# A change to a kernel

A Trainium2 kernel in raw Bass. Each change is traced through the code before it is run; then its result is given, and at the end why.

## The inputs

From the reference program:

~~~python
kernel_name = 'mk_seq_preln_d2_jaxref_r8_2b5cf1'
~~~

The reference program's inputs, by name, type and shape:

~~~text
L0_attn_x: float32 [1, 2048, 128]
L0_attn_wq: float32 [128, 1024]
L0_attn_wk: float32 [128, 1024]
L0_attn_wv: float32 [128, 1024]
L0_attn_wo: float32 [1024, 128]
L0_attn_ws1: float32 [128, 32]
L0_attn_bs1: float32 [32]
L0_attn_ws2: float32 [32, 1]
L0_attn_bs2: float32 [1]
L0_ffn_q_proj_w: float32 [128, 128]
L0_ffn_router_w: float32 [48, 128]
L0_ffn_aux_keys: float32 [512, 128]
L0_ffn_aux_values: float32 [512, 128]
L0_ffn_reliability_mask: float32 [512]
L0_ffn_unc_w1: float32 [32, 128]
L0_ffn_unc_b1: float32 [32]
L0_ffn_unc_w2: float32 [1, 32]
L0_ffn_unc_b2: float32 [1]
L0_ffn_gate_w1: float32 []
L0_ffn_gate_bias: float32 []
L1_attn_Wq: float32 [128, 128]
L1_attn_bq: float32 [128]
L1_attn_Wk: float32 [128, 128]
L1_attn_bk: float32 [128]
L1_attn_Wv: float32 [128, 128]
L1_attn_bv: float32 [128]
L1_attn_Wo: float32 [128, 128]
L1_attn_bo: float32 [128]
L1_ffn_alpha: float32 []
L1_ffn_w_gate: float32 [128, 8]
L1_ffn_b_gate: float32 [8]
L1_ffn_W1m: float32 [128, 512]
L1_ffn_b1m: float32 [512]
L1_ffn_W2m: float32 [512, 128]
L1_ffn_b2m: float32 [128]
L1_ffn_W1e: float32 [8, 128, 512]
L1_ffn_b1e: float32 [8, 512]
L1_ffn_W2e: float32 [8, 512, 128]
L1_ffn_b2e: float32 [8, 128]
~~~

## The kernel

This version passes the check below. Parts that the changes do not touch are left out, as marked.

~~~python
from contextlib import ExitStack
import numpy as np
import concourse.bass as bass
from concourse import mybir
F32 = mybir.dt.float32
BF16 = mybir.dt.bfloat16
F32R = mybir.dt.float32r
U32 = mybir.dt.uint32
ACT = mybir.ActivationFunctionType
ALU = mybir.AluOpType
AX_X = mybir.AxisListType.X
P = 128
N = 2048
D = 128
NT = N // P
BANK = 512
NC = N // BANK
TPB = BANK // P
EPS = 1e-5
H0, HD0, G0 = 16, 64, 32
PAIRS = H0 // 2
WL = P + G0
F32_LOW = -3.4028234663852886e38
MASKED = -1e30
RD, NKEY, UH = 48, 512, 32
# ... lines 26 to 29 left out
HALFP = P // 2
VCOLS = 32
HID, NE = 512, 8
HT = HID // P
# ... lines 34 to 40 stand in the diff
        rstd_ready = ctx.enter_context(nc.semaphore(f"{tag}_rstd_ready"))
# ... lines 42 to 48 stand in the diff
        FILLERS = 6
# ... lines 50 to 62 stand in the diff
                own = slice(half * HALF, (half + 1) * HALF)
                dve.wait_ge(variance_steps, steps)
                for t in range(half * HALF, (half + 1) * HALF):
                    nc.vector.bn_aggr(m.moments[:, t * 2:t * 2 + 2], m.stats[:, t * 6:t * 6 + 6]).then_inc(variance_steps, 1)
                dve.wait_ge(variance_steps, steps + HALF)
                nc.vector.tensor_scalar(m.rstd[:, own], mv[:, own, 1], EPS, None, ALU.add).then_inc(variance_steps, 1)
            def invert(half):
                own = slice(half * HALF, (half + 1) * HALF)
                dve.wait_ge(std_ready, half + 1)
                nc.vector.reciprocal(m.rstd[:, own], m.std[:, own]).then_inc(rstd_ready, 1)
            def normalise(half):
                dve.wait_ge(rstd_ready, half + 1)
                for t in range(half * HALF, (half + 1) * HALF):
                    if t % TPB != POOL_TILE:
                        nc.vector.tensor_scalar(m.xn[:, t * D:(t + 1) * D], m.x[:, t * D:(t + 1) * D],
                                                mv[:, t, 0:1], m.rstd[:, t:t + 1], ALU.subtract, ALU.mult).then_inc(xn_ready, 1)
# ... lines 79 to 87 left out
        def _(pool):
            for t in range(POOL_TILE, NT, TPB):
                pool.wait_ge(rstd_ready, t // HALF + 1)
                nc.gpsimd.tensor_scalar(m.xn[:, t * D:(t + 1) * D], m.x[:, t * D:(t + 1) * D],
                                        mv[:, t, 0:1], m.rstd[:, t:t + 1], ALU.subtract, ALU.mult).then_inc(xn_pool_ready, 1)
        @block.scalar
        def _(act):
            for half in range(2):
                own = slice(half * HALF, (half + 1) * HALF)
                act.wait_ge(variance_steps, (2 * HALF + 1, 4 * HALF + 2)[half])
                nc.scalar.activation(m.std[:, own], m.rstd[:, own], ACT.Sqrt).then_inc(std_ready, 1)
            for c in range(NC):
                act.wait_ge(turned, c + 1)
                nc.scalar.activation(m.xnT[:, c * BANK:(c + 1) * BANK], m.psum[:, c, :], ACT.Copy)
        @block.tensor
        def _(pe):
            def keep_clock():
                nc.tensor.matmul(m.psum[:, NC, 0:P], m.ident[:, :], m.ones[:, :], start=True, stop=True)
            for step in range(2, 3 * HALF, 2):
                pe.wait_ge(variance_steps, step)
                keep_clock()
            for _ in range(FILLERS):
                keep_clock()
            for c in range(NC):
                pe.wait_ge(xn_ready, (TPB - 1) * (c + 1))
                pe.wait_ge(xn_pool_ready, c + 1)
                for i in range(TPB):
                    t = TPB * c + i
                    mm = nc.tensor.transpose(m.psum[:, c, i * P:(i + 1) * P], m.xn[:, t * D:(t + 1) * D], m.ident[:, :])
                mm.then_inc(turned, 1)
def setup_block(nc, m, a):
# ... lines 119 to 135 stand in the diff
            nc.gpsimd.memset(m.identb[:, :], 0.0).then_inc(zeroed, 1)
            nc.gpsimd.memset(m.split_ident[:, :, :], 0.0).then_inc(zeroed, 1)
# ... lines 138 to 147 stand in the diff
                                    base=0, pattern=[[-1, P]], channel_multiplier=1).then_inc(patterned, 1)
            for part in range(2):
                for g0 in (0, P // 2):
                    rows = slice(g0, g0 + P // 2)
                    pool.wait_ge(patterned, 2 + 2 * (2 * part + g0 // (P // 2)))
                    i, w = m.split_ident[rows, part, :], m.split_mask[rows, part, :]
# ... lines 154 to 157 left out
def attn0_block(nc, m, a, loads):
    SCALE = HD0 ** -0.5
    TW = 3 * P
    with ExitStack() as ctx:
        def sb(name, shape, dt=F32):
# ... lines 163 to 176 stand in the diff
        pt = sb("pt", [P, 2, TW])
        oT = sb("oT", [P, 4, P])
        ws2r = sb("ws2r", [UH, P])
# ... lines 180 to 188 stand in the diff
        score_gelu = sem("score_gelu")
        score_ready = sem("score_ready")
        score_saved = sem("score_saved")
        low_ready = sem("low_ready")
        gtok_ready = sem("gtok_ready")
        q_ready, q_saved = sem("q_ready"), sem("q_saved")
        k_ready, k_saved = sem("k_ready"), sem("k_saved")
        v_ready, v_saved = sem("v_ready"), sem("v_saved")
        g_ready, g_saved = sem("g_ready"), sem("g_saved")
# ... lines 198 to 204 left out
        block = ctx.enter_context(nc.Block())
        ROUND = 2 * NT
# ... lines 207 to 214 stand in the diff
                return None
            return i // NT + 1, k // 3, "qkv"[k % 3]
        @block.sync
        def _(sp):
            def load_w(pair, b):
                for i, w in enumerate((a["L0_attn_wq"], a["L0_attn_wk"], a["L0_attn_wv"])):
# ... lines 221 to 229 stand in the diff
                for b in range(2):
                    sp.wait_ge(v_ready, r * 2 * NC + (b + 1) * NC)
                    load_w(r * 2 + (2 + b), b)
                for b in range(2):
                    sp.wait_ge(wo_done, r * ROUND + (b + 1) * NT)
                    load_wo(r * 2 + (2 + b), b)
# ... lines 236 to 247 stand in the diff
                if what == "v":
                    for i in range(TPB):
                        t = TPB * c + i
                        mm = nc.tensor.matmul(m.psum[:, bank, i * P:(i + 1) * P], m.xnT[:, t * P:(t + 1) * P],
                                              w_cur[:, b, 2, :], start=True, stop=True)
                    mm.then_inc(v_ready, 1)
                elif what == "q":
                    nc.tensor.matmul(m.psum[:, bank, :], w_cur[:, b, 0, :], m.xnT[:, c * BANK:(c + 1) * BANK],
# ... lines 256 to 259 left out
            def step(r, i, more=True):
                if i < ROUND or more:
                    b, s = i // NT % 2, i % NT
                    if s == 0:
                        pe.wait_ge(q_saved, r * 2 * NC + (i // NT + 1) * NC)
                        pe.wait_ge(k_saved, r * 2 * NC + (i // NT + 1) * NC)
                        pe.wait_ge(g_saved, r * 2 + i // NT + 1)
                    if i >= 2:
                        pe.wait_ge(exp_ready, r * ROUND + i - 1)
                    half = [slice(j * HD0, (j + 1) * HD0) for j in range(2)]
                    bank = S_B + i % 2 * 2
# ... lines 271 to 273 left out
                    for part in range(2):
                        for j in range(2):
                            mm = nc.tensor.matmul(m.psum[:, bank + j, 0:P], m.split_ident[half[j], part, :],
                                                  m.split_mask[half[j], part, :], start=False, stop=(part == 1))
                    mm.then_inc(scores_ready, 1)
                if job(i, more) and job(i, more)[1:] == (0, "q"):
# ... lines 280 to 286 stand in the diff
                    if w >= 1:
                        pe.wait_ge(pt_saved, r * ROUND + w)
                    for j in range(3):
                        mm = nc.tensor.transpose(m.psum[:, T_B, j * P:(j + 1) * P], pr[:, w % 4, j * P:(j + 1) * P],
                                                 m.ident[:, :])
                    mm.then_inc(pt_ready, 1)
                w = i - 3
                if 0 <= w < ROUND or (w >= ROUND and more):
# ... lines 295 to 302 left out
                    for j in range(2):
                        mm = nc.tensor.matmul(ob, vz[:, b, j, s, :], pt[:, w % 2, j * P:(j + 1) * P],
                                              start=False, stop=(j == 1))
                    mm.then_inc(o_ready, 1)
# ... lines 307 to 316 left out
                if job(i, more):
                    q, c, what = job(i, more)
                    if what == "q" and c == 0:
                        pe.wait_ge(g_saved, r * 2 + q + 1)
                    elif what == "q":
                        pe.wait_ge(v_saved, r * 2 * NC + q * NC + c)
                    elif what == "k":
                        pe.wait_ge(q_saved, r * 2 * NC + q * NC + c + 1)
                    else:
# ... lines 326 to 336 stand in the diff
                    pe.wait_ge(k_saved, c)
                project(0, c, "k", Y_B)
# ... lines 339 to 344 stand in the diff
                for i in range(LAG, ROUND + LAG):
                    step(r, i)
            for i in range(LAG, ROUND + LAG):
                step(LAST, i, more=False)
        @block.vector
        def _(dve):
            dve.sem_inc(y_added, 1)
# ... lines 352 to 368 stand in the diff
                    mm = nc.vector.tensor_copy(gv[j * G0:(j + 1) * G0, b, j * HD0:(j + 1) * HD0],
                                               gv_ps[j * G0:(j + 1) * G0, j * HD0:(j + 1) * HD0])
                mm.then_inc(g_saved, 1)
            def save_keys(r, q, c, bank):
                dve.wait_ge(k_ready, r * 2 * NC + q * NC + c + 1)
                nc.vector.tensor_copy(kx[:, q % 2, TPB * c:TPB * (c + 1), 0:P],
                                      m.psum[:, bank, :].rearrange("p (t k) -> p t k", t=TPB)).then_inc(k_saved, 1)
            def save_values(r, q, c, bank):
                dve.wait_ge(v_ready, r * 2 * NC + q * NC + c + 1)
                src = m.psum[:, bank, :].rearrange("p (t k) -> p t k", t=TPB)
                for j in range(2):
                    h = slice(j * HD0, (j + 1) * HD0)
                    mm = nc.vector.tensor_copy(vz[:, q % 2, j, TPB * c:TPB * (c + 1), h], src[:, :, h])
                mm.then_inc(v_saved, 1)
            def step(r, i, more=True):
                if job(i - 1, more):
# ... lines 385 to 387 left out
                    elif what == "v":
                        save_values(r, q, c, J_B)
                if i < ROUND or more:
# ... lines 391 to 393 left out
                    smw = m.psum[:, S_B + i % 2 * 2:S_B + i % 2 * 2 + 2, :]
                    nc.vector.tensor_reduce(nmax[:, i % 4, 0:2], smw[:, :, 0:P], AX_X, ALU.max, negate=True)
# ... lines 396 to 402 stand in the diff
                    nc.vector.reciprocal(rtotal[:, w % 4, :], total[:, w % 4, :]).then_inc(rtotal_ready, 1)
                w = i - 2
                if 0 <= w < ROUND or (w >= ROUND and more):
# ... lines 406 to 408 left out
                    nc.vector.tensor_copy(pt[:, w % 2, :], m.psum[:, T_B, 0:TW]).then_inc(pt_saved, 1)
                if i % TPB == TPB - 1 and i > LAG:
                    g = i // TPB - 1
                    dve.wait_ge(wo_done, r * ROUND + TPB * (g + 1))
# ... lines 413 to 423 stand in the diff
                for i in range(LAG, ROUND + LAG):
                    step(r, i)
            for i in range(LAG, ROUND + LAG):
                step(LAST, i, more=False)
# ... lines 428 to 434 stand in the diff
                                     ACT.Copy, scale=SCALE).then_inc(q_saved, 1)
            def step(r, i, more=True):
                if job(i - 1, more) and job(i - 1, more)[2] == "q":
                    save_queries(r, job(i - 1, more)[0], job(i - 1, more)[1])
                if i < ROUND or more:
# ... lines 440 to 442 left out
                    for j in range(2):
                        sc = m.psum[:, S_B + i % 2 * 2 + j, :]
                        nc.scalar.activation(pr[:, i % 4, j * P:(j + 1) * P], sc[:, 0:P], ACT.Exp,
                                             bias=nmax[:, i % 4, j:j + 1], accum_out=total[:, i % 4, j:j + 1])
                        mm = nc.scalar.activation(pr[:, i % 4, 2 * P + j * G0:2 * P + (j + 1) * G0],
                                                  sc[:, P:WL], ACT.Exp,
                                                  bias=nmax[:, i % 4, 2 + j:3 + j], accum_out=total[:, i % 4, 2 + j:3 + j])
                    mm.then_inc(exp_ready, 1)
                w = i - 3
                if 0 <= w < ROUND or (w >= ROUND and more):
                    act.wait_ge(o_ready, r * ROUND + w + 1)
                    nc.scalar.activation(oT[:, w % 4, :], m.psum[:, O_B, 0:P], ACT.Copy).then_inc(o_saved, 1)
# ... lines 455 to 461 left out
            for i in range(LAG, ROUND + LAG):
# ... lines 463 to 474 stand in the diff
                    for cols, r in ((slice(0, 2 * P), slice(0, 2)), (slice(2 * P, 2 * WL), slice(2, 4))):
                        prw = pr[:, w % 4, cols].rearrange("p (j c) -> p j c", j=2)
                        rb = rtotal[:, w % 4, r].rearrange("p (j o) -> p j o", o=1).broadcast_to(list(prw.shape))
                        mm = nc.gpsimd.tensor_tensor(prw, prw, rb, ALU.mult)
                    mm.then_inc(probs_ready, 1)
def memory_block(nc, m, a):
    REPLACED = -3e38
    REL_ROW = P // 2
    with ExitStack() as ctx:
        def sb(name, shape, dt=F32):
# ... lines 485 to 494 stand in the diff
        gate = sb("gate", [P, NT])
# ... lines 496 to 503 left out
        wsum = sb("wsum", [P, NT])
# ... lines 505 to 511 stand in the diff
        sigmoid_ready, gate_step, gate_ready = sem("sigmoid_ready"), sem("gate_step"), sem("gate_ready")
        stats_ready, var_ready, x_added = sem("m_stats_ready"), sem("m_var_ready"), sem("x_added")
# ... lines 514 to 517 left out
        block = ctx.enter_context(nc.Block())
# ... lines 519 to 549 stand in the diff
                    nc.tensor.matmul(m.psum[:, 6, 0:1], m.ones[:, :], logvar_sum[:, :], start=True, stop=True).then_inc(total_ready, 1)
                t = s - 2
                if 0 <= t < NT:
# ... lines 553 to 555 left out
                    for i in range(NKEY // P):
                        mm = nc.tensor.transpose(m.psum[:, 2 + t % 2, i * P:(i + 1) * P], wt[:, t % 2, i * P:(i + 1) * P],
                                                 m.ident[:, :])
                    mm.then_inc(wT_ready, 1)
                t = s - 3
                if 0 <= t < NT:
# ... lines 562 to 566 left out
                    for i in range(NKEY // P):
                        mm = nc.tensor.matmul(m.psum[:, 6 + t % 2, 0:D], wT[:, t % 2, i * P:(i + 1) * P],
                                              m.av[:, i * D:(i + 1) * D], start=(i == 0), stop=(i == NKEY // P - 1))
                    mm.then_inc(agg_ready, 1)
        @block.sync
        def _(sp):
            sp.wait_ge(zeroed, 2)
            sp.dma_start(rkT[REL_ROW:REL_ROW + 1, :], a["L0_ffn_reliability_mask"].rearrange("(o n) -> o n", o=1)).then_inc(rel_loaded, 16)
        @block.gpsimd
        def _(pool):
            nc.gpsimd.memset(rqT[:, :], 0.0).then_inc(zeroed, 1)
            nc.gpsimd.memset(rkT[:, :], 0.0).then_inc(zeroed, 1)
            pool.wait_ge(zeroed, 2)
            nc.gpsimd.memset(rqT[REL_ROW:REL_ROW + 1, :], 1.0).then_inc(one_row, 1)
            pool.wait_ge(one_row, 1)
            nc.gpsimd.tensor_tensor(m.x[:, :], m.x[:, :], m.xn[:, :], ALU.add).then_inc(x_added, 1)
# ... lines 583 to 593 left out
        @block.vector
# ... lines 595 to 610 stand in the diff
                dve.wait_ge(gate_step, 1)
                nc.vector.reciprocal(norm[:, :], norm[:, :]).then_inc(gate_step, 1)
                dve.wait_ge(gate_step, 2)
                nc.vector.tensor_scalar(logvar[:, :], logvar[:, :], norm[:, 0:1], 0.5, ALU.mult, ALU.mult).then_inc(gate_step, 1)
                dve.wait_ge(sigmoid_ready, 1)
                dve.wait_ge(gate_step, 3)
                nc.vector.scalar_tensor_tensor(gate[:, :], learned[:, :], 2.5, logvar[:, :], ALU.mult, ALU.add).then_inc(gate_step, 1)
                dve.wait_ge(gate_step, 4)
                nc.vector.tensor_scalar(gate[:, :], gate[:, :], 0.0, 5.0, ALU.max, ALU.min).then_inc(gate_step, 1)
            for s in range(NT + 4):
# ... lines 621 to 628 left out
                if 0 <= t < NT:
# ... lines 630 to 633 left out
                    nc.vector.scalar_tensor_tensor(wt[:, t % 2, :], sr[:, t % 2, :], REPLACED, ex[:, t % 2, :], ALU.is_equal,
                                                   ALU.mult, accum_out=wsum[:, t:t + 1]).then_inc(wt_ready, 1)
                if s < NT:
                    dve.wait_ge(best_ready, s + 1)
                    nc.vector.tensor_scalar(nbest[:, s:s + 1], best[:, s, 0:1], -1.0, None, ALU.mult).then_inc(nbest_ready, 1)
# ... lines 639 to 642 left out
                if 0 <= t < NT:
# ... lines 644 to 646 left out
                    nc.vector.tensor_scalar(coef[:, t:t + 1], coef[:, t:t + 1], gate[:, t:t + 1], None, ALU.mult).then_inc(coef_ready, 1)
                t = s - 4
                if 0 <= t < NT:
# ... lines 650 to 653 left out
                    nc.vector.scalar_tensor_tensor(xt, m.psum[:, 6 + t % 2, 0:D], coef[:, t:t + 1], xt,
                                                   ALU.mult, ALU.add).then_inc(y_added, 1)
                if s == 1:
# ... lines 657 to 672 stand in the diff
                    act.wait_ge(replaced, t - 3)
# ... lines 674 to 681 stand in the diff
                    if s >= 2:
                        act.wait_ge(wt_ready, s - 1)
                    nc.scalar.activation(ex[:, s % 2, :], sc[:, s % 4, :], ACT.Exp, bias=nbest[:, s:s + 1]).then_inc(ex_ready, 1)
                if s == 1:
                    act.wait_ge(gate_step, 5)
                    nc.scalar.activation(gate[:, :], gate[:, :], ACT.Sigmoid, scale=m.gw[:, 0:1], bias=m.gb[:, 0:1])\
                        .then_inc(gate_ready, 1)
                t = s - 1
                if 0 <= t < NT:
# ... lines 691 to 693 left out
                    nc.scalar.activation(wT[:, t % 2, :], m.psum[:, 2 + t % 2, :], ACT.Copy).then_inc(wT_saved, 1)
# ... lines 695 to 709 left out
        def sb(name, shape, dt=F32):
            return ctx.enter_context(nc.sbuf_tensor(name, shape, dt))
        def sem(name):
            return ctx.enter_context(nc.semaphore(name))
# ... lines 714 to 720 left out
        rot_ready, high_ready, low_ready = sem("rot_ready"), sem("high_ready"), sem("part_low_ready")
        v_ready, v_saved = sem("v1_ready"), sem("v1_saved")
        block = ctx.enter_context(nc.Block())
# ... lines 724 to 726 left out
        def _(pe):
            pe.wait_ge(swapped, 4)
            for u in range(JOBS):
                i, c = 1 - u // NC, u % NC
                if u >= 3:
                    pe.wait_ge(partner_ready, u - 2)
                rhs = m.xnT[:, c * BANK:(c + 1) * BANK]
                nc.tensor.matmul(m.psum[:, 2 * (u % 3), :], weights[i][:, :], rhs, start=True, stop=True)
                nc.tensor.matmul(m.psum[:, 2 * (u % 3) + 1, :], wsw[:, i, :], rhs, start=True, stop=True).then_inc(qk_ready, 1)
            for c in range(NC):
                if c >= 2:
                    pe.wait_ge(v_saved, c - 1)
                for i in range(TPB):
                    t = c * TPB + i
                    mm = nc.tensor.matmul(m.psum[:, 6 + c % 2, i * P:(i + 1) * P], m.xnT[:, t * P:(t + 1) * P], m.wvT[:, :],
                                          start=True, stop=True)
                mm.then_inc(v_ready, 1)
# ... lines 744 to 765 left out
        def _(act):
            for u in range(JOBS):
                i, c = 1 - u // NC, u % NC
                act.wait_ge(rot_ready, u + 1)
                nc.scalar.activation(parts[:, i, 0, c * BANK:(c + 1) * BANK], rot[:, u % 3, :], ACT.Copy).then_inc(high_ready, 1)
            for c in range(NC):
                act.wait_ge(v_ready, c + 1)
                nc.scalar.activation(m.v1[:, c * TPB:(c + 1) * TPB, :].rearrange("p t d -> p (t d)"), m.psum[:, 6 + c % 2, :],
                                     ACT.Copy).then_inc(v_saved, 1)
        @block.gpsimd
        def _(pool):
            for u in range(JOBS):
                i, c = 1 - u // NC, u % NC
                pool.wait_ge(high_ready, u + 1)
                cols = slice(c * BANK, (c + 1) * BANK)
                nc.gpsimd.tensor_tensor(parts[:, i, 1, cols], rot[:, u % 3, :], parts[:, i, 0, cols].bitcast(F32),
                                        ALU.subtract).then_inc(low_ready, 1)
        @block.sync
        def _(sp):
            for u in range(JOBS):
                i, c = 1 - u // NC, u % NC
                cols = slice(c * BANK, (c + 1) * BANK)
                sp.wait_ge(low_ready, u + 1)
                sp.dma_start((m.q_parts, m.k_parts)[i].rearrange("s r n -> r s n")[:, :, cols],
                             parts[:, i, :, cols].bitcast(F32)).then_inc(m.stored[u % 2], 16)
                if u >= 1:
                    load_first(m, sp, u - 1)
def attn1_block(nc, m, a, loads):
    SCALE = HD1 ** -0.5
    with ExitStack() as ctx:
        def sb(name, shape, dt=F32):
            return ctx.enter_context(nc.sbuf_tensor(name, shape, dt))
        def sem(name):
            return ctx.enter_context(nc.semaphore(name))
        SLOTS = 2
        VB = 3
# ... lines 802 to 810 left out
        loaded = [sem(f"qk_loaded{b}") for b in range(2 * SLOTS)]
# ... lines 812 to 820 left out
        stats_ready, moments_ready, var_ready = sem("stats3_ready"), sem("moments3_ready"), sem("var3_ready")
# ... lines 822 to 824 left out
        block = ctx.enter_context(nc.Block())
        M_B, A_B = 0, 6
# ... lines 827 to 835 left out
        MOVED = (H1 - 1) * HD1
        OUT_B = (2, 3)
        HALF = NT // 2
        POOL_TILE = TPB - 1
        FILLERS = 6
        mv = m.moments[:, :].rearrange("p (t c) -> p t c", c=2)
        halves = m.psum[:, :, :].rearrange("p b (i c) -> p (b i) c", i=2)
        FIRST_HALF = (0, 8, 12, 4)
# ... lines 844 to 1164 left out
        def sb(name, shape, dt=F32):
            return ctx.enter_context(nc.sbuf_tensor(name, shape, dt))
        def sem(name):
            return ctx.enter_context(nc.semaphore(name))
# ... lines 1169 to 1188 left out
        block = ctx.enter_context(nc.Block())
# ... lines 1190 to 1261 left out
        def _(pool):
            pool.wait_ge(b2_step, NETS)
            pool.wait_ge(y_added, 2)
            x = m.x[:, :].rearrange("p (t d) -> p t d", d=D)
            nc.gpsimd.tensor_tensor(x, x, b2s[:, :].rearrange("p (o d) -> p o d", o=1).broadcast_to([P, NT, D]),
                                    ALU.add).then_inc(b2_added, 1)
        @block.scalar
        def _(act):
            act.wait_ge(step, 2)
            nc.scalar.activation(pw[:, :], lg[:, :], ACT.Exp, bias=nlg[:, 0:1], accum_out=psum_1[:, :]).then_inc(exp_done, 1)
            b1f = b1[:, :, :].rearrange("p i k -> p (i k)")
            for u, (c, i) in enumerate(HIDDEN):
                for k in range(HT):
                    n = u * HT + k
                    act.wait_ge(h_ready, n + 1)
                    nc.scalar.activation(hT[:, c % 2, i * HT + k, :], m.psum[:, n % RING, :], ACT.Gelu_apprx_tanh,
                                         bias=b1f[:, i * HT + k:i * HT + k + 1]).then_inc(h_saved, 1)
# ... lines 1279 to 1327 left out
def build(nc, a, out):
    with ExitStack() as ctx:
        def sb(name, shape, dt=F32):
            return ctx.enter_context(nc.sbuf_tensor(name, shape, dt))
# ... lines 1332 to 1334 left out
        m.xnT = sb("xnT", [P, N])
# ... lines 1336 to 1339 left out
        m.ident = sb("ident", [P, P])
        m.identb = sb("identb", [P, P], BF16)
        m.ones = sb("ones", [P, P])
        m.split_ident = sb("split_ident", [P, 2, P], BF16)
        m.split_mask = sb("split_mask", [P, 2, P], BF16)
        m.ws1 = sb("ws1", [P, UH])
        m.bs1 = sb("bs1", [UH, 1])
# ... lines 1347 to 1363 stand in the diff
        m.bq, m.bk, m.bqs, m.bks, m.bv = sb("bq", [P, 1]), sb("bk", [P, 1]), sb("bqs", [P, 1]), sb("bks", [P, 1]), sb("bv", [P, D])
        m.cos, m.sin = sb("cos", [P, N]), sb("sin", [P, N])
        m.wg, m.bg, m.alpha = sb("wg", [P, NE]), sb("bg", [1, NE]), sb("alpha", [1, 1])
        freq = (1.0 / np.float32(10000.0) ** (np.arange(0, HD1, 2, dtype=np.float32) / HD1)).astype(np.float32)
        angle = np.arange(N, dtype=np.float32)[None, :] * np.repeat(freq, 2)[:, None]
        sign = np.where(np.arange(HD1) % 2, 1.0, -1.0).astype(np.float32)[:, None]
        cos_t = nc.inline_tensor(np.tile(np.cos(angle), (H1, 1)).astype(np.float32), "cos_table").ap()
# ... lines 1371 to 1382 stand in the diff
        loads += [(m.cos[:, :], cos_t), (m.sin[:, :], sin_t), (m.wg[:, :], a["L1_ffn_w_gate"]),
# ... lines 1384 to 1390 stand in the diff
        main = network(m, 0, a["L1_ffn_W1m"], a["L1_ffn_W2m"], a["L1_ffn_b1m"], row(a["L1_ffn_b2m"]))
        ln_block(nc, m, "ln1")
        with ExitStack() as layer:
            def lb(name, shape, dt=F32):
                return layer.enter_context(nc.sbuf_tensor(name, shape, dt))
            m.qf, m.kf = lb("qf", [P, 2, N], F32R), lb("kf", [P, 2, N], F32R)
            m.fill = lb("fill", [P, BANK], F32R)
            m.parts = lb("parts", [P, 2, PARTS, N], F32R)
            m.stored = [layer.enter_context(nc.semaphore(f"parts_stored{i}")) for i in range(2)]
            m.first_k = layer.enter_context(nc.semaphore("first_k"))
            m.first_q = [layer.enter_context(nc.semaphore(f"first_q{c}")) for c in range(NC)]
# ... lines 1402 to 1436 left out
~~~

## The check

Each version is built for the chip and then run in the instruction-level simulator with its race detector on. The run must end, and the outputs must be finite and agree with the reference within bounds. A version can fail by a data race, a semaphore race, a deadlock, NaN or inf, wrong values, a read of memory that it has not written, or a refusal by the build. The simulator fills memory that was never written with NaN and refuses most reads of bytes that still belong to an earlier tile.

## Change 1, to the kernel above

~~~diff
--- before.py
+++ after.py
@@ -34,7 +34,7 @@
 NETS = 3
 class Memory:
     pass
-def ln_block(nc, m, tag, loads=()):
+def ln_block(nc, m, tag, first=False):
     with ExitStack() as ctx:
         variance_steps = ctx.enter_context(nc.semaphore(f"{tag}_variance_steps"))
         std_ready = ctx.enter_context(nc.semaphore(f"{tag}_std_ready"))
@@ -42,7 +42,6 @@
         xn_ready = ctx.enter_context(nc.semaphore(f"{tag}_xn_ready"))
         xn_pool_ready = ctx.enter_context(nc.semaphore(f"{tag}_xn_pool_ready"))
         turned = ctx.enter_context(nc.semaphore(f"{tag}_turned"))
-        loaded = ctx.enter_context(nc.semaphore(f"{tag}_loaded")) if loads else None
         block = ctx.enter_context(nc.Block())
         POOL_TILE = TPB - 1
         HALF = NT // 2
@@ -50,13 +49,13 @@
         mv = m.moments[:, :].rearrange("p (t c) -> p t c", c=2)
         @block.sync
         def _(sp):
-            for dst, src in loads:
-                sp.dma_start(dst, src, allow_slow_non_contiguous=True).then_inc(loaded, 16)
-            if loads:
-                sp.wait_ge(loaded, 16 * len(loads))
+            if first:
+                sp.wait_ge(m.small_loaded, 16 * 4)
         @block.vector
         def _(dve):
             def stats(half):
+                if first:
+                    dve.wait_ge(m.x_loaded[half], 16)
                 for t in range(half * HALF, (half + 1) * HALF):
                     nc.vector.bn_stats(m.stats[:, t * 6:t * 6 + 6], m.x[:, t * D:(t + 1) * D]).then_inc(variance_steps, 1)
             def variances(half, steps):
@@ -119,17 +118,25 @@
     with ExitStack() as ctx:
         zeroed = ctx.enter_context(nc.semaphore("zeroed"))
         patterned = ctx.enter_context(nc.semaphore("patterned"))
-        loaded = ctx.enter_context(nc.semaphore("loaded"))
         block = ctx.enter_context(nc.Block())
         @block.sync
         def _(sp):
-            sp.dma_start(m.x[:, :].rearrange("p (t d) -> p t d", d=D),
-                         a["L0_attn_x"][0].rearrange("(t p) d -> p t d", p=P)).then_inc(loaded, 16)
-            sp.dma_start(m.ws1[:, :], a["L0_attn_ws1"]).then_inc(loaded, 16)
-            sp.dma_start(m.bs1[:, :], a["L0_attn_bs1"].rearrange("(p o) -> p o", o=1)).then_inc(loaded, 16)
-            sp.dma_start(m.ws2[:, :], a["L0_attn_ws2"]).then_inc(loaded, 16)
-            sp.dma_start(m.bs2[:, :], a["L0_attn_bs2"].rearrange("(o c) -> o c", o=1).broadcast_to([P, 1])).then_inc(loaded, 16)
-            sp.wait_ge(loaded, 5 * 16)
+            for half in range(2):
+                own = slice(half * NT // 2, (half + 1) * NT // 2)
+                sp.dma_start(m.x[:, :].rearrange("p (t d) -> p t d", d=D)[:, own, :],
+                             a["L0_attn_x"][0].rearrange("(t p) d -> p t d", p=P)[:, own, :]).then_inc(m.x_loaded[half], 16)
+            sp.dma_start(m.ws1[:, :], a["L0_attn_ws1"]).then_inc(m.small_loaded, 16)
+            sp.dma_start(m.bs1[:, :], a["L0_attn_bs1"].rearrange("(p o) -> p o", o=1)).then_inc(m.small_loaded, 16)
+            sp.dma_start(m.ws2[:, :], a["L0_attn_ws2"]).then_inc(m.small_loaded, 16)
+            sp.dma_start(m.bs2[:, :], a["L0_attn_bs2"].rearrange("(o c) -> o c", o=1).broadcast_to([P, 1])).then_inc(m.small_loaded, 16)
+            for i, w in enumerate((a["L0_attn_wq"], a["L0_attn_wk"], a["L0_attn_wv"])):
+                sp.dma_start(m.w_cur[:, 0, i, :], w[:, 0:P]).then_inc(m.w_even_loaded, 16)
+        @block.vector
+        def _(dve):
+            for j in range(2):
+                nc.vector.memset(m.vz[:, :, j, :, (1 - j) * HD0:(2 - j) * HD0], 0.0)
+            nc.vector.memset(m.gv[:, :, :], 0.0)
+            nc.vector.memset(m.pr[:, :, 2 * WL:3 * P], 0.0)
         @block.gpsimd
         def _(pool):
             nc.gpsimd.memset(m.ident[:, :], 0.0).then_inc(zeroed, 1)
@@ -138,10 +145,11 @@
             nc.gpsimd.memset(m.split_mask[:, :, :], 0.0).then_inc(zeroed, 1)
             nc.gpsimd.memset(m.ones[:, :], 1.0).then_inc(zeroed, 1)
             nc.gpsimd.memset(m.wo_last[:, :], 0.0).then_inc(zeroed, 1)
-            pool.wait_ge(zeroed, 6)
+            nc.gpsimd.memset(m.uw2_cols[:, :], 0.0).then_inc(zeroed, 1)
+            pool.wait_ge(zeroed, 7)
             for c in range(NC):
                 nc.gpsimd.memset(m.wo_last[c * VCOLS:c * VCOLS + 1, D:D + 1], 1.0).then_inc(zeroed, 1)
-            pool.wait_ge(zeroed, 10)
+            pool.wait_ge(zeroed, 11)
             nc.gpsimd.affine_select(out=m.ident[:, :], in_=m.ident[:, :], compare_op=ALU.not_equal, fill=1.0,
                                     base=0, pattern=[[-1, P]], channel_multiplier=1).then_inc(patterned, 1)
             nc.gpsimd.affine_select(out=m.identb[:, :], in_=m.identb[:, :], compare_op=ALU.not_equal, fill=1.0,
@@ -163,14 +171,12 @@
             return ctx.enter_context(nc.sbuf_tensor(name, shape, dt))
         def sem(name):
             return ctx.enter_context(nc.semaphore(name))
-        w_cur = sb("w_cur", [P, 2, 3, P])
+        w_cur = m.w_cur
         wo_cur = sb("wo_cur", [P, 2, D])
         qs = sb("qs", [P, 2, N])
         kx = sb("kx", [P, 2, NT, WL])
-        vz = sb("vz", [P, 2, 2, NT, P])
-        gv = sb("gv", [P, 2, P])
+        vz, gv, pr = m.vz, m.gv, m.pr
         gtok = sb("gtok", [P, 2 * G0])
-        pr = sb("pr", [P, 4, TW])
         nmax = sb("nmax", [P, 4, 4])
         total = sb("total", [P, 4, 4])
         rtotal = sb("rtotal", [P, 4, 4])
@@ -180,9 +186,8 @@
         gate_h = sb("gate_h", [UH, 1])
         gate_s = sb("gate_s", [P, 1])
         gate_m = sb("gate_m", [P, 1], U32)
-        w_loaded = (sem("w_even_loaded"), sem("w_odd_loaded"))
+        w_loaded = (m.w_even_loaded, sem("w_odd_loaded"))
         wo_loaded = (sem("wo_even_loaded"), sem("wo_odd_loaded"))
-        zeroed = sem("zeroed0")
         ws2_spread = sem("ws2_spread")
         token_copied = sem("token_copied")
         score_hidden = sem("score_hidden")
@@ -207,8 +212,9 @@
         LAG = 4
         LAST = PAIRS // 2 - 1
         S_B, T_B, O_B, Y_B, J_B = 0, 4, 5, 6, 7
-        gk_ps = m.psum[:, J_B, 0:G0]
-        gv_ps = m.psum[0:2 * G0, J_B, P:2 * P]
+        HIDDEN_B, SCORE_B = 0, 1
+        def globals_in(bank):
+            return m.psum[:, bank, 0:G0], m.psum[0:2 * G0, bank, P:2 * P]
         def job(i, more):
             k = i % NT - LAG
             if i < 0 or k < 0 or i >= ROUND or (i >= NT and not more):
@@ -221,9 +227,9 @@
                     sp.dma_start(w_cur[:, b, i, :], w[:, bass.ds(pair * P, P)]).then_inc(w_loaded[b], 16)
             def load_wo(pair, b):
                 sp.dma_start(wo_cur[:, b, :], a["L0_attn_wo"][bass.ds(pair * P, P), :]).then_inc(wo_loaded[b], 16)
-            for b in range(2):
-                load_w(b, b)
-                load_wo(b, b)
+            load_wo(0, 0)
+            load_w(1, 1)
+            load_wo(1, 1)
             for dst, src in loads:
                 sp.dma_start(dst, src, allow_slow_non_contiguous=True).then_inc(later_loaded, 16)
             for r in range(0, LAST):
@@ -236,12 +242,9 @@
             sp.wait_ge(later_loaded, 16 * len(loads))
         @block.tensor
         def _(pe):
-            nc.tensor.matmul(m.psum[0:UH, J_B, 0:1], m.ws1[:, :], m.xnT[:, 0:1], start=True, stop=True).then_inc(score_hidden, 1)
-            pe.wait_ge(score_gelu, 1)
-            pe.wait_ge(ws2_spread, 1)
-            nc.tensor.matmul(m.psum[:, Y_B, 0:1], ws2r[:, :], gate_h[:, :], start=True, stop=True).then_inc(score_ready, 1)
-            pe.wait_ge(gtok_ready, 1)
-            def project_globals(b):
+            nc.tensor.matmul(m.psum[0:UH, HIDDEN_B, 0:1], m.ws1[:, :], m.xnT[:, 0:1], start=True, stop=True).then_inc(score_hidden, 1)
+            def project_globals(b, bank):
+                gk_ps, gv_ps = globals_in(bank)
                 nc.tensor.matmul(gk_ps, w_cur[:, b, 1, :], gtok[:, 0:G0], start=True, stop=True)
                 nc.tensor.matmul(gv_ps, gtok[:, :], w_cur[:, b, 2, :], start=True, stop=True).then_inc(g_ready, 1)
             def project(b, c, what, bank):
@@ -280,7 +283,7 @@
                     q = job(i, more)[0]
                     pe.wait_ge(w_loaded[q % 2], (r + q // 2) * 48 + 48)
                     pe.wait_ge(v_saved, r * 2 * NC + q * NC)
-                    project_globals(q % 2)
+                    project_globals(q % 2, J_B)
                 w = i - 2
                 if 0 <= w < ROUND or (w >= ROUND and more):
                     pe.wait_ge(probs_ready, r * ROUND + w + 1)
@@ -326,11 +329,8 @@
                         pe.wait_ge(k_saved, r * 2 * NC + q * NC + c + 1)
                     project(q % 2, c, what, J_B)
             pe.wait_ge(w_loaded[0], 48)
-            project_globals(0)
             for c in range(NC):
-                if c == 0:
-                    pe.wait_ge(g_saved, 1)
-                else:
+                if c >= 1:
                     pe.wait_ge(q_saved, c)
                 project(0, c, "q", J_B)
                 if c >= 1:
@@ -339,6 +339,13 @@
                 if c >= 1:
                     pe.wait_ge(v_saved, c)
                 project(0, c, "v", O_B)
+                if c == 0:
+                    pe.wait_ge(score_gelu, 1)
+                    pe.wait_ge(ws2_spread, 1)
+                    nc.tensor.matmul(m.psum[:, SCORE_B, 0:1], ws2r[:, :], gate_h[:, :], start=True, stop=True).then_inc(score_ready, 1)
+                if c == 1:
+                    pe.wait_ge(gtok_ready, 1)
+                    project_globals(0, T_B)
             for i in range(LAG):
                 step(0, i)
             for r in range(0, LAST):
@@ -352,17 +359,19 @@
             nc.vector.tensor_scalar(ws2r[:, :], m.ones[0:UH, :], m.ws2[:, 0:1], None, ALU.mult).then_inc(ws2_spread, 1)
             nc.vector.tensor_copy(gtok[:, 0:G0], m.xnT[:, 0:G0]).then_inc(token_copied, 1)
             nc.vector.tensor_copy(gtok[:, G0:2 * G0], m.xnT[:, 0:G0]).then_inc(token_copied, 1)
-            dve.wait_ge(score_ready, 1)
-            nc.vector.tensor_scalar(gate_s[:, :], m.psum[:, Y_B, 0:1], m.bs2[:, 0:1], None, ALU.add).then_inc(score_saved, 1)
-            dve.wait_ge(score_saved, 1)
-            nc.vector.tensor_scalar(gate_m[:, :], gate_s[:, :], F32_LOW, None, ALU.is_lt).then_inc(low_ready, 1)
-            dve.wait_ge(low_ready, 1)
-            dve.wait_ge(token_copied, 2)
-            for j in range(2):
-                nc.vector.copy_predicated(gtok[:, j * G0:j * G0 + 1], gate_m[:, :], m.xnT[:, G0:G0 + 1])\
-                    .then_inc(*((gtok_ready, 1) if j else (token_copied, 1)))
-            def save_globals(r, q):
+            def choose_token():
+                dve.wait_ge(score_ready, 1)
+                nc.vector.tensor_scalar(gate_s[:, :], m.psum[:, SCORE_B, 0:1], m.bs2[:, 0:1], None, ALU.add).then_inc(score_saved, 1)
+                dve.wait_ge(score_saved, 1)
+                nc.vector.tensor_scalar(gate_m[:, :], gate_s[:, :], F32_LOW, None, ALU.is_lt).then_inc(low_ready, 1)
+                dve.wait_ge(low_ready, 1)
+                dve.wait_ge(token_copied, 2)
+                for j in range(2):
+                    nc.vector.copy_predicated(gtok[:, j * G0:j * G0 + 1], gate_m[:, :], m.xnT[:, G0:G0 + 1])\
+                        .then_inc(*((gtok_ready, 1) if j else (token_copied, 1)))
+            def save_globals(r, q, bank):
                 b = q % 2
+                gk_ps, gv_ps = globals_in(bank)
                 dve.wait_ge(g_ready, r * 2 + q + 1)
                 nc.vector.tensor_copy(kx[:, b, :, P:WL], gk_ps.rearrange("p (o g) -> p o g", o=1).broadcast_to([P, NT, G0]))
                 for j in range(2):
@@ -396,7 +405,7 @@
                     nc.vector.tensor_reduce(nmax[:, i % 4, 2:4], smw[:, :, P:WL], AX_X, ALU.max,
                                             negate=True).then_inc(max_ready, 1)
                 if job(i, more) and job(i, more)[1:] == (0, "q"):
-                    save_globals(r, job(i, more)[0])
+                    save_globals(r, job(i, more)[0], J_B)
                 w = i - 1
                 if 0 <= w < ROUND or (w >= ROUND and more):
                     dve.wait_ge(exp_ready, r * ROUND + w + 1)
@@ -413,11 +422,13 @@
                     dve.wait_ge(y_added, r * 2 * NC + g + 1)
                     xg = m.x[:, g % NC * BANK:(g % NC + 1) * BANK]
                     nc.vector.tensor_tensor(xg, xg, m.psum[:, Y_B, :], ALU.add).then_inc(y_added, 1)
-            dve.wait_ge(zeroed, 1)
-            save_globals(0, 0)
             for c in range(NC):
                 save_keys(0, 0, c, Y_B)
                 save_values(0, 0, c, O_B)
+                if c == 0:
+                    choose_token()
+                if c == 1:
+                    save_globals(0, 0, T_B)
             for i in range(LAG):
                 step(0, i)
             for r in range(0, LAST):
@@ -428,7 +439,7 @@
         @block.scalar
         def _(act):
             act.wait_ge(score_hidden, 1)
-            nc.scalar.activation(gate_h[:, :], m.psum[0:UH, J_B, 0:1], ACT.Gelu, bias=m.bs1[:, 0:1]).then_inc(score_gelu, 1)
+            nc.scalar.activation(gate_h[:, :], m.psum[0:UH, HIDDEN_B, 0:1], ACT.Gelu, bias=m.bs1[:, 0:1]).then_inc(score_gelu, 1)
             def save_queries(r, q, c):
                 act.wait_ge(q_ready, r * 2 * NC + q * NC + c + 1)
                 nc.scalar.activation(qs[:, q % 2, c * BANK:(c + 1) * BANK], m.psum[:, J_B, :],
@@ -463,12 +474,6 @@
                 step(LAST, i, more=False)
         @block.gpsimd
         def _(pool):
-            nc.gpsimd.memset(gv[:, :, :], 0.0).then_inc(zeroed, 1)
-            for j in range(2):
-                other = slice((1 - j) * HD0, (2 - j) * HD0)
-                nc.gpsimd.memset(vz[:, :, j, :, other], 0.0).then_inc(zeroed, 1)
-            nc.gpsimd.memset(pr[:, :, 2 * WL:TW], 0.0).then_inc(zeroed, 1)
-            pool.wait_ge(zeroed, 4)
             for p in range(0, PAIRS):
                 for w in range(NT):
                     pool.wait_ge(rtotal_ready, p * NT + w + 1)
@@ -485,10 +490,11 @@
             return ctx.enter_context(nc.sbuf_tensor(name, shape, dt))
         def sem(name):
             return ctx.enter_context(nc.semaphore(name))
-        qyT = sb("qyT", [P, N])
+        qp = sb("qp", [P, P])
+        routed = sb("routed", [P, RD])
         rqT = sb("rqT", [P, N])
         rkT = sb("rkT", [P, NKEY])
-        h1T = sb("h1T", [UH, N])
+        h1T = sb("h1T", [P, BANK])
         logvar = sb("logvar", [P, NT])
         logvar_sum = sb("logvar_sum", [P, 1])
         learned = sb("learned", [P, NT])
@@ -505,7 +511,7 @@
         coef = sb("coef", [P, NT])
         zeroed, one_row, rel_loaded = sem("zeroed1"), sem("one_row"), sem("rel_loaded")
         edge_rows, filled = sem("edge_rows"), sem("filled")
-        qy_ready, qy_saved = sem("qy_ready"), sem("qy_saved")
+        product_ready, product_saved = sem("product_ready"), sem("product_saved")
         rq_ready, rq_saved = sem("rq_ready"), sem("rq_saved")
         h1_ready, h1_saved = sem("h1_ready"), sem("h1_saved")
         learned_ready, logvar_ready, total_ready = sem("learned_ready"), sem("logvar_ready"), sem("total_ready")
@@ -519,31 +525,34 @@
         mv = m.moments[:, :].rearrange("p (t c) -> p t c", c=2)
         @block.tensor
         def _(pe):
+            nc.tensor.transpose(m.psum[:, 5, 0:P], m.qpT[:, :], m.ident[:, :]).then_inc(product_ready, 1)
             for c in range(NC):
-                nc.tensor.matmul(m.psum[:, c, :], m.qpT[:, :], m.xnT[:, c * BANK:(c + 1) * BANK],
-                                 start=True, stop=True).then_inc(qy_ready, 1)
+                mm = nc.tensor.matmul(m.psum[c * UH:(c + 1) * UH, 4, :], m.uw1T[:, :], m.xnT[:, c * BANK:(c + 1) * BANK],
+                                      start=True, stop=True)
+            mm.then_inc(h1_ready, 1)
+            pe.wait_ge(product_saved, 1)
+            nc.tensor.matmul(m.psum[:, 6, 0:RD], qp[:, :], m.rwT[:, :], start=True, stop=True).then_inc(product_ready, 1)
+            nc.tensor.matmul(m.psum[0:RD, 7, :], m.rwT[:, :], m.akT[:, :], start=True, stop=True).then_inc(rq_ready, 1)
+            pe.wait_ge(product_saved, 2)
             for c in range(NC):
-                nc.tensor.matmul(m.psum[0:UH, 4 + c, :], m.uw1T[:, :], m.xnT[:, c * BANK:(c + 1) * BANK],
-                                 start=True, stop=True).then_inc(h1_ready, 1)
-            for c in range(NC):
-                pe.wait_ge(qy_saved, c + 1)
-                nc.tensor.matmul(m.psum[0:RD, c, :], m.rwT[:, :], qyT[:, c * BANK:(c + 1) * BANK],
+                nc.tensor.matmul(m.psum[0:RD, c, :], routed[:, :], m.xnT[:, c * BANK:(c + 1) * BANK],
                                  start=True, stop=True).then_inc(rq_ready, 1)
-            pe.wait_ge(h1_saved, NC)
-            nc.tensor.matmul(m.psum[0:RD, 4, :], m.rwT[:, :], m.akT[:, :],
-                             start=True, stop=True).then_inc(rq_ready, 1)
-            pe.wait_ge(rq_saved, NC + 1)
             pe.wait_ge(one_row, 1)
             pe.wait_ge(rel_loaded, 16)
             for s in range(NT + 3):
+                if s < 2:
+                    pe.wait_ge(rq_saved, s + 2)
+                elif s == 2:
+                    pe.wait_ge(rq_saved, NC + 1)
                 if s < NT:
                     if s >= 2:
                         pe.wait_ge(sc_saved, s - 1)
                     nc.tensor.matmul(m.psum[:, s % 2, :], rqT[:, s * P:(s + 1) * P], rkT[:, :],
                                      start=True, stop=True).then_inc(sc_ready, 1)
                 if s == 1:
-                    for t in range(NT):
-                        mm = nc.tensor.matmul(m.psum[:, 5, t:t + 1], h1T[:, t * P:(t + 1) * P], m.uw2T[:, :],
+                    pe.wait_ge(h1_saved, 1)
+                    for i in range(TPB):
+                        mm = nc.tensor.matmul(m.psum[:, 5, i * NC:(i + 1) * NC], h1T[:, i * P:(i + 1) * P], m.uw2_cols[:, :],
                                               start=True, stop=True)
                     mm.then_inc(learned_ready, 1)
                     pe.wait_ge(logvar_ready, 1)
@@ -595,16 +604,15 @@
         def _(dve):
             for t in range(NT):
                 nc.vector.bn_stats(m.stats[:, t * 6:t * 6 + 6], m.xn[:, t * D:(t + 1) * D]).then_inc(stats_ready, 1)
+            dve.wait_ge(zeroed, 2)
+            dve.wait_ge(rq_ready, 1)
+            nc.vector.tensor_scalar(rkT[0:RD, :], m.psum[0:RD, 7, :], RD ** -0.5, None, ALU.mult).then_inc(rq_saved, 1)
+            for c in range(NC):
+                dve.wait_ge(rq_ready, c + 2)
+                nc.vector.tensor_copy(rqT[0:RD, c * BANK:(c + 1) * BANK], m.psum[0:RD, c, :]).then_inc(rq_saved, 1)
             dve.wait_ge(stats_ready, NT)
             for t in range(NT):
                 nc.vector.bn_aggr(m.moments[:, t * 2:t * 2 + 2], m.stats[:, t * 6:t * 6 + 6]).then_inc(var_ready, 1)
-            dve.wait_ge(zeroed, 2)
-            for c in range(NC + 1):
-                dve.wait_ge(rq_ready, c + 1)
-                if c < NC:
-                    nc.vector.tensor_copy(rqT[0:RD, c * BANK:(c + 1) * BANK], m.psum[0:RD, c, :]).then_inc(rq_saved, 1)
-                else:
-                    nc.vector.tensor_scalar(rkT[0:RD, :], m.psum[0:RD, c, :], RD ** -0.5, None, ALU.mult).then_inc(rq_saved, 1)
             def gates():
                 dve.wait_ge(total_ready, 1)
                 nc.vector.tensor_scalar(norm[:, :], m.psum[:, 6, 0:1], 1.0 / N, 1e-6, ALU.mult, ALU.add).then_inc(gate_step, 1)
@@ -657,16 +665,12 @@
                     gates()
         @block.scalar
         def _(act):
-            for c in range(NC):
-                act.wait_ge(qy_ready, c + 1)
-                nc.scalar.activation(qyT[:, c * BANK:(c + 1) * BANK], m.psum[:, c, :], ACT.Copy).then_inc(qy_saved, 1)
-            for c in range(NC):
-                act.wait_ge(h1_ready, c + 1)
-                nc.scalar.activation(h1T[:, c * BANK:(c + 1) * BANK], m.psum[0:UH, 4 + c, :], ACT.Gelu,
-                                     bias=m.ub1[:, 0:1]).then_inc(h1_saved, 1)
-            act.wait_ge(var_ready, NT)
-            nc.scalar.activation(logvar[:, :], mv[:, :, 1], ACT.Ln, bias=m.ones[:, 0:1], accum_out=logvar_sum[:, :])\
-                .then_inc(logvar_ready, 1)
+            act.wait_ge(product_ready, 1)
+            nc.scalar.activation(qp[:, :], m.psum[:, 5, 0:P], ACT.Copy).then_inc(product_saved, 1)
+            act.wait_ge(product_ready, 2)
+            nc.scalar.activation(routed[:, :], m.psum[:, 6, 0:RD], ACT.Copy).then_inc(product_saved, 1)
+            act.wait_ge(h1_ready, 1)
+            nc.scalar.activation(h1T[:, :], m.psum[:, 4, :], ACT.Gelu, bias=m.ub1[:, 0:1]).then_inc(h1_saved, 1)
             def save_scores(t):
                 act.wait_ge(sc_ready, t + 1)
                 if t >= 4:
@@ -674,8 +678,12 @@
                 nc.scalar.activation(sc[:, t % 4, :], m.psum[:, t % 2, :], ACT.Copy).then_inc(sc_saved, 1)
             save_scores(0)
             save_scores(1)
+            act.wait_ge(var_ready, NT)
+            nc.scalar.activation(logvar[:, :], mv[:, :, 1], ACT.Ln, bias=m.ones[:, 0:1], accum_out=logvar_sum[:, :])\
+                .then_inc(logvar_ready, 1)
             act.wait_ge(learned_ready, 1)
-            nc.scalar.activation(learned[:, :], m.psum[:, 5, 0:NT], ACT.Sigmoid, bias=m.ub2[:, 0:1]).then_inc(sigmoid_ready, 1)
+            nc.scalar.activation(learned[:, :].rearrange("p (c i) -> p c i", i=TPB),
+                                 m.psum[:, 5, 0:NT].rearrange("p (i c) -> p c i", c=NC), ACT.Sigmoid, bias=m.ub2[:, 0:1]).then_inc(sigmoid_ready, 1)
             for s in range(NT + 1):
                 if s < NT:
                     act.wait_ge(nbest_ready, s + 1)
@@ -1347,17 +1355,19 @@
         m.ws2 = sb("ws2", [UH, 1])
         m.bs2 = sb("bs2", [P, 1])
         m.wo_last = sb("wo_last", [P, D + 1])
+        m.uw2_cols = sb("uw2_cols", [P, NC])
         m.xnT_sum = sb("xnT_sum", [P, NC])
         m.psum = ctx.enter_context(nc.psum_tensor("psum", [P, 8, BANK], F32))
-        setup_block(nc, m, a)
-        ln_block(nc, m, "ln0")
+        m.x_loaded = [ctx.enter_context(nc.semaphore(f"x_half{i}_loaded")) for i in range(2)]
+        m.small_loaded = ctx.enter_context(nc.semaphore("small_loaded"))
+        m.w_even_loaded = ctx.enter_context(nc.semaphore("w_even_loaded"))
         def row(ap):
             return ap.rearrange("(o d) -> o d", o=1)
         def column(ap):
             return ap.rearrange("(p o) -> p o", o=1)
         m.qpT, m.rwT, m.akT = sb("qpT", [P, P]), sb("rwT", [P, RD]), sb("akT", [P, NKEY])
         m.av = sb("av", [P, NKEY // P * D])
-        m.uw1T, m.ub1, m.uw2T, m.ub2 = sb("uw1T", [P, UH]), sb("ub1", [UH, 1]), sb("uw2T", [UH, 1]), sb("ub2", [P, 1])
+        m.uw1T, m.ub1, m.uw2_cols, m.ub2 = sb("uw1T", [P, UH]), sb("ub1", [P, 1]), m.uw2_cols, sb("ub2", [P, 1])
         m.gw, m.gb = sb("gw", [P, 1]), sb("gb", [P, 1])
         m.woT, m.bo = sb("woT", [P, P]), sb("bo", [P, D])
         m.wqT, m.wkT, m.wvT = sb("wqT", [P, P]), sb("wkT", [P, P]), sb("wvT", [P, P])
@@ -1371,12 +1381,15 @@
         sin_t = nc.inline_tensor(np.tile(np.sin(angle) * sign, (H1, 1)).astype(np.float32), "sin_table").ap()
         loads = [(m.qpT[:, :], a["L0_ffn_q_proj_w"]), (m.rwT[:, :], a["L0_ffn_router_w"]), (m.akT[:, :], a["L0_ffn_aux_keys"]),
                  (m.av[:, :].rearrange("p (k d) -> p k d", d=D), a["L0_ffn_aux_values"].rearrange("(k p) d -> p k d", p=P)),
-                 (m.uw1T[:, :], a["L0_ffn_unc_w1"]), (m.ub1[:, :], column(a["L0_ffn_unc_b1"])), (m.uw2T[:, :], a["L0_ffn_unc_w2"]),
+                 (m.uw1T[:, :], a["L0_ffn_unc_w1"]),
                  (m.ub2[:, :], row(a["L0_ffn_unc_b2"]).broadcast_to([P, 1])), (m.gw[:, :], row(a["L0_ffn_gate_w1"]).broadcast_to([P, 1])),
                  (m.gb[:, :], row(a["L0_ffn_gate_bias"]).broadcast_to([P, 1])),
                  (m.wqT[:, :], a["L1_attn_Wq"]), (m.wkT[:, :], a["L1_attn_Wk"]), (m.wvT[:, :], a["L1_attn_Wv"]),
                  (m.woT[:, :], a["L1_attn_Wo"]), (m.bq[:, :], column(a["L1_attn_bq"])), (m.bk[:, :], column(a["L1_attn_bk"])),
                  (m.bv[:, :], row(a["L1_attn_bv"]).broadcast_to([P, D])), (m.bo[:, :], row(a["L1_attn_bo"]).broadcast_to([P, D]))]
+        for c in range(NC):
+            rows = slice(c * UH, (c + 1) * UH)
+            loads += [(m.ub1[rows, :], column(a["L0_ffn_unc_b1"])), (m.uw2_cols[rows, c:c + 1], a["L0_ffn_unc_w2"])]
         for dst, src in ((m.bqs, a["L1_attn_bq"]), (m.bks, a["L1_attn_bk"])):
             for k in range(2):
                 loads.append((dst[k:P:2, :], src.rearrange("(f two) -> two f", two=2)[1 - k].rearrange("(p o) -> p o", o=1)))
@@ -1384,7 +1397,13 @@
                   (m.bg[:, :], row(a["L1_ffn_b_gate"])), (m.alpha[:, :], row(a["L1_ffn_alpha"]))]
         for c in range(NC):
             loads.append((m.wo_last[c * VCOLS + HD1:c * VCOLS + 2 * HD1, 0:D], a["L1_attn_Wo"][(H1 - 1) * HD1:H1 * HD1, :]))
-        attn0_block(nc, m, a, loads)
+        with ExitStack() as layer:
+            def lb(name, shape, dt=F32):
+                return layer.enter_context(nc.sbuf_tensor(name, shape, dt))
+            m.w_cur, m.vz, m.gv, m.pr = lb("w_cur", [P, 2, 3, P]), lb("vz", [P, 2, 2, NT, P]), lb("gv", [P, 2, P]), lb("pr", [P, 4, 3 * P])
+            setup_block(nc, m, a)
+            ln_block(nc, m, "ln0", first=True)
+            attn0_block(nc, m, a, loads)
         m.w1 = sb("w1", [P, NETS, HID])
         m.w2 = sb("w2", [P, NETS, HT, D])
         m.b1, m.b2 = sb("b1", [P, NETS, HT]), sb("b2", [P, NETS, D])
~~~

### Trace

1. Hunks, in the diff's order.
 - `ln_block`: `loads` becomes `first`; SP waits on `m.small_loaded`, DVE on `m.x_loaded[half]`.
 - `setup_block`: x is loaded in two halves; four small loads; three loads into `m.w_cur[:, 0]`; DVE memsets of `vz`, `gv`, `pr`; a Pool memset of `uw2_cols`, with `zeroed` counts 7 and 11.
 - `attn0_block`: four buffers come from `m`; `zeroed0` goes; hidden uses bank 0, score bank 1, first globals bank T_B = 4; token choice and first globals move into the prologue's c loop.
 - `memory_block`: `qp` and `routed` replace `qyT`; `h1T` becomes [128, 512] in bank 4; the order of `rq_ready` changes; Ln moves after two score saves.
 - `build`: `ub1` becomes [P, 1], `uw2T` becomes `uw2_cols`; loads are added per c; a `layer` stack encloses setup, ln0 and attn0.

2. x loading. `own` is 0:8, then 8:16, each with its own semaphore reaching 16. DVE waits before each half's `bn_stats`. Pool and later DVE reads of x follow `rstd_ready`, which descends from the stats of that half. ACT and PE read only derived data. The four small loads share one semaphore, and the wait is for all 64, so no partial count is trusted. Both halves are covered.

3. Do the unsignalled DVE memsets reach their readers? They lie in setup's block; `gv`, `vz` and `pr` are next touched two blocks later. ln_block's own final `nc.scalar.activation(m.xnT[...], ACT.Copy)` carries no increment, yet PE reads `xnT` in the following block, so the kernel relies on block exit to order engines. The memsets rest on the same ordering. Their ranges are 64 of 128 columns per `j`, all of `gv`, and `pr` columns 320:384, just what the removed Pool memsets covered. The removed `dve.wait_ge(zeroed, 1)` and `pool.wait_ge(zeroed, 4)` therefore have no remaining work.

4. Pool counts: ident, identb, split_ident, split_mask, ones, wo_last and uw2_cols make 7; four single-row memsets make 11. Both waits match. The `uw2_cols` memset precedes its DMAs, which attn0 issues a block later. Those write rows c*32:(c+1)*32 of column c, leaving zeros elsewhere.

5. `w_cur`. Setup issues 3 × 16 = 48 on `m.w_even_loaded`; attn0's SP no longer calls `load_w(0, 0)`. PE waits `w_loaded[0]` at 48 before using it. This DMA outlives its block, but the semaphore and the buffer live in `build`, beyond both blocks. The next even load waits `v_ready` at NC = 4, the v matmul of c = 3, after the globals matmuls at c = 1. The Trainium skill (TensorE) says MATMULs start and complete in program order, so the old weights are finished with.

6. Could the new prologue deadlock? PE: hidden into bank 0; c = 0: q bank 7, k bank 6, v bank 5, wait `score_gelu` and `ws2_spread`, score into bank 1. ACT's Gelu needs only `score_hidden`; DVE's `ws2r` is issued first. DVE: keys 0, values 0, `choose_token`, which signals `gtok_ready`. PE at c = 1 waits q_saved 1, k_saved 1, v_saved 1, then `gtok_ready`, then globals. DVE's c = 1 saves come before `save_globals`, and their matmuls come before PE's globals. At c = 3 the waits are 3, 3, 3, all supplied. No cycle appears.

7. Do the moved banks collide? Bank 0 is read by ACT and released by `score_gelu`, which PE waits on before any score step. Bank 1 is read by DVE before `gtok_ready`. Bank 4 is read by `save_globals`; the s == 0 step waits `g_saved` 1, and T_B transposes start at w = 0, i = 2. Bank 7 no longer holds globals initially, so dropping `g_saved` before q c = 0 exposes nothing. In the loop `globals_in(J_B)` restores the old place, with its waits unchanged. The `gk` and `gv` groups are single matmuls on disjoint columns with no later accumulation, so the second `start=True` harms nothing.

8. Memory algebra. The old result was rwT.T @ (qpT.T @ xnT). Now `qp` is the transpose of qpT, `routed` = qp.T @ rwT = qpT @ rwT with shape [128, 48], and routed.T @ xnT equals the old product up to rounding. `product_ready` goes 1, 2 and `product_saved` 1, 2; PE waits 1 before the qp matmul and 2 before the four chunks.

9. Hidden layer. Four M = 32 outputs start at partitions 0, 32, 64, 96 of bank 4. The Trainium skill's tiling section permits column tiles at those starts and requires the output's start to match; its PSUM page keeps clearing per quadrant, so the four `start=True` matmuls are independent. The outputs fill all 128 partitions and `h1_ready` is on the last. `ub1` is loaded into all four row groups. The loop `for i in range(TPB)` gives column i*4 + c = sum over u of h1[c, u, i*128+p] * w2[u], which is token tile t = 4c + i. The sigmoid reads "(i c) -> c i" and writes "(c i)": for c = 2, i = 3, PSUM column 14 goes to learned column 11. Correct for the unchanged gate code.

10. Is `rq_ready` renumbered consistently? Bank 7 for rkT signals 1, chunks c signal c + 2. DVE waits 1, then 2..5, and `rq_saved` reaches 1..5. PE at s = 0 waits 2 (rkT and chunk 0, so bank 0 is free); at s = 1 waits 3 (bank 1 free); at s = 2 waits 5, before transposes reach bank 2. Query tiles 0 to 3 all lie in chunk 0. DVE may be reading bank 1 or 2 while PE writes 0 or 1, which are separate banks.

11. Banks 4 to 7. Bank 5's transpose is copied before `product_saved` 1, then takes learned at s = 1. Bank 6 is copied before `product_saved` 2, then takes the total. Bank 7 is read before `rq_saved` 1, and its first aggregate is t = 1 at s = 4. Bank 4 has no later use in the printed lines of `memory_block`.

12. Does moving Ln stall PE? At s = 1 PE issues the second score matmul, waits `h1_saved`, issues learned, then waits `logvar_ready`. ACT's `save_scores(1)` needs only that score matmul; Ln then needs `var_ready` 16. DVE reaches `bn_aggr` after `rq_saved` 5, which needs no matmul issued in the s loop. ACT next waits `learned_ready`, already issued. The ring is open.

13. Space and names. The four layer buffers merely move out of attn0's stack while attn0's other buffers stay; the growth there is a 16-byte `uw2_cols` in place of `uw2T`. In `memory_block` `qyT` (8 KiB) goes and `h1T` falls to 2 KiB. `m.w1` is still allocated after attn0's buffers close. `m.uw2_cols` exists before setup; its reassignment keeps the same handle. All `loads` are appended before `attn0_block` runs.

14. Weighing. No fault was met. The riskiest new access is PE's score write into bank 0 at s = 0, now issued before all router chunks are saved; `pe.wait_ge(rq_saved, s + 2)` closes it. Unproved remnants are block exit ordering the DVE memsets, supported by the unsignalled `xnT` writes, and omitted pieces of the memory loops. The forecast is a pass.

Verdict before the run: it passes the check (chance of passing: 87 in 100).

### Result

The version passed the check. It also gave the right result on a Trainium2 chip.

## Why change 1 passed

A near version failed with a data race:

~~~text
PsumBankConflict: PSUM bank conflict (core 0): Activation READ(psum) and the earlier PE WRITE(psum) both use PSUM bank 7, partitions 0-31, and nothing orders them: the earlier instruction is PE instruction #35 and engine Activation is only synchronized with PE instructions through #34.
Prior Instruction I-374 :  PE Matmult wait:S[w_even_loaded]>=48 out=[dt.float32@psum_set+3584:[[4096, 128], [1, 512]]] in=[dt.float32@xnT_set:[[2048, 128], [1, 512]], dt.float32@w_cur_set:[[768, 128], [1, 128]]] start_tensor_calc=True stop_tensor_calc=True tile_size=(128, 128) tile_position=(0, 0)  update:S[q_ready]++1
[cut]
~~~

From that version to this one:

~~~diff
--- before.py
+++ after.py
@@ -440,5 +440,5 @@
         def _(act):
             act.wait_ge(score_hidden, 1)
-            nc.scalar.activation(gate_h[:, :], m.psum[0:UH, J_B, 0:1], ACT.Gelu, bias=m.bs1[:, 0:1]).then_inc(score_gelu, 1)
+            nc.scalar.activation(gate_h[:, :], m.psum[0:UH, HIDDEN_B, 0:1], ACT.Gelu, bias=m.bs1[:, 0:1]).then_inc(score_gelu, 1)
             def save_queries(r, q, c):
                 act.wait_ge(q_ready, r * 2 * NC + q * NC + c + 1)
~~~

The easiest place to break is the score chain, whose wait moved behind projections. PE now issues the hidden matmul, then the q, k and v projections of c = 0 into banks 7, 6 and 5, and only then `pe.wait_ge(score_gelu, 1)`. ACT's Gelu can therefore run while q fills bank 7. What keeps it right is that the hidden value and its reader both use bank 0: `m.psum[0:UH, HIDDEN_B, 0:1]`. PE next writes bank 0 in the first score step, after the `score_gelu` wait.

The near version left the Gelu reading `J_B`, bank 7. The message names an Activation READ of bank 7, partitions 0-31, against PE instruction #35, whose `w_even_loaded` wait, full-bank output and `q_ready` update fit the first q projection. ACT is synchronized only through #34, likely the hidden matmul behind `score_hidden`. The reading instruction is cut from the message, but 0-31 fits `0:UH` and the Gelu line is the only difference.

Before this change `J_B` was safe because PE waited on `score_gelu` before any projection.

The rule, from the message, is that two engines using one PSUM bank and the same partitions must be ordered; the Trainium skill's PSUM page says the same per bank and quadrant.

The trace in hindsight. The forecast was right. Step 7 decided it: bank 0 is read by ACT and released by `score_gelu` before any score step, which is the property the near version lost. Step 14 ranked the router's bank 0 write as riskiest; that access is also closed, by `pe.wait_ge(rq_saved, s + 2)`. No step's conclusion is false, but step 4's "a block later" is miscounted: ln0's block stands between, so attn0 issues the `uw2_cols` loads two blocks after setup's memset. The result agrees with block exit ordering the unsignalled DVE memsets for this program, but does not test it alone: the simulator accepted it and the chip run gave the right result. Step 11's remark on bank 4 and the later memory loops rested partly on left-out lines; the result agrees with it.

To carry over. When a wait is moved behind other matmuls, list each PSUM bank written before the wait's new place. Check that every reader the wait used to protect reads, under its new name, a bank and quadrant that none of those matmuls writes, or is ordered before them in another way, as `pe.wait_ge(rq_saved, s + 2)` does here.
